# A change to a kernel

A Trainium2 kernel in raw Bass. Each change is traced through the code before it is run; then its result is given, and at the end why.

## The inputs

From the reference program:

~~~python
kernel_name = 'mk_seq_preln_d1_jaxref_r4_f90dc3'
~~~

The reference program's inputs, by name, type and shape:

~~~text
L0_attn_x: float32 [4, 1024, 256]
L0_attn_time_maa_k: float32 [1, 1, 256]
L0_attn_time_maa_v: float32 [1, 1, 256]
L0_attn_time_maa_r: float32 [1, 1, 256]
L0_attn_time_maa_g: float32 [1, 1, 256]
L0_attn_time_decay: float32 [16, 1]
L0_attn_time_faaaa: float32 [16, 1]
L0_attn_Wr: float32 [256, 256]
L0_attn_Wk: float32 [256, 256]
L0_attn_Wv: float32 [256, 256]
L0_attn_Wg: float32 [256, 256]
L0_attn_Wo: float32 [256, 256]
L0_attn_ln_w: float32 [256]
L0_attn_ln_b: float32 [256]
L0_ffn_gate_w: float32 [8, 256]
L0_ffn_w1: float32 [8, 256, 896]
L0_ffn_w2: float32 [8, 896, 256]
L0_ffn_w3: float32 [8, 256, 896]
~~~

## The kernel

This version passes the check below. Parts that the changes do not touch are left out, as marked.

~~~python
from contextlib import ExitStack
import numpy as np
import concourse.bass as bass
from concourse import mybir
F32 = mybir.dt.float32
F32R = mybir.dt.float32r
I32 = mybir.dt.int32
U32 = mybir.dt.uint32
ALU = mybir.AluOpType
ACT = mybir.ActivationFunctionType
AX_X = mybir.AxisListType.X
P = 128
B, T, C = 4, 1024, 256
NTOK = B * T
H = 16
N = C // H
KT = C // P
Q = P
TPS = 2
W = TPS * Q
STEPS = NTOK // W
SPB = T // W
HG = 4
NG = H // HG
GPS = TPS * NG
HPB = H // KT
# ... lines 27 to 55 left out
    def wait(self, eng, sem, per=1, more=0):
        v = self.count(per, more)
        if self.reg is None:
            if v > 0:
                eng.wait_ge(sem, v)
        else:
            assert per * (self.least + self.const) + more > 0
            eng.wait_ge(sem, v)
            if eng in At.alone:
                eng.sem_inc(At.alone[eng], 1)
    def valid(self, n):
        return self.reg is not None or 0 <= self.const < n
# ... lines 68 to 116 left out
def phase_a(nc, sb, ps, ctx, sem, ident, x, maa, decay_row, decay_ch, u_row, weights, lnw, lnb, gateT, disp, out,
# ... lines 118 to 133 left out
    dmask = sb("dmask", [P, H, Q])
    kdecay = sb("kdecay", [P, H])
    rdecay = sb("rdecay", [P, KT, Q])
# ... lines 137 to 140 left out
    lag_i = sb("lag_i", [P, Q], I32)
    empty_i = sb("empty_i", [P, ST // 2], I32)
    lag = sb("lag", [P, Q])
    col_i = sb("col_i", [P, Q], I32)
    colf = sb("colf", [P, Q])
    rest_i = sb("rest_i", [P, 1], I32)
    rest = sb("rest", [P, 1])
    iota_i = sb("iota_i", [P, E], I32)
    iota_e = sb("iota_e", [P, E])
    base_i = sb("base_i", [P, E], I32)
    base0 = sb("base0", [P, E])
    base = sb("base", [P, E])
    tok = sb("tok", [P, NTOK // P], I32)
    mhalf = sb("mhalf", [P, TPS])
    EH = ST // 2
    empty = wraw[0][:, 0:EH * ROW].rearrange("p (t c) -> p t c", c=ROW)
    mv1 = sb("mv1", [P, TPS, 2])
    st1 = sb("st1", [P, TPS, 6])
    var1 = sb("var1", [P, TPS])
    rstd1 = sb("rstd1", [P, TPS])
    xn = sb("xn", [P, TPS, C])
    xT = [sb(f"xT{k}", [P, KT, W + 1]) for k in range(2)]
    diff = sb("diff", [P, KT, W])
    mixed = [sb(f"mixed{k}", [P, KT, W]) for k in range(2)]
    mix_hi = [sb(f"mix_hi{k}", [P, KT, W], F32R) for k in range(4)]
    mix_lo = [sb(f"mix_lo{k}", [P, KT, W], F32R) for k in range(4)]
    rT = sb("rT", [P, KT, W])
    r_heads = sb("r_heads", [P, KT, HPB, W])
    r_dec = sb("r_dec", [P, KT, W])
    kT = sb("kT", [P, KT, W])
    k_dec = sb("k_dec", [P, TPS, C])
    v_pad = sb("v_pad", [P, TPS, H // 2, 4, N])
    gT = [sb(f"gT{k}", [P, KT, W]) for k in range(2)]
    attm = [sb(f"attm{k}", [P, HG, Q]) for k in range(4)]
    state = [sb(f"state{k}", [P, KT, P]) for k in range(2)]
    kvm = sb("kvm", [P, KT, P])
    ysq = sb("ysq", [P, KT, W])
    gvar = sb("gvar", [P, TPS * H])
    grstd = sb("grstd", [P, TPS, C])
    yn = sb("yn", [P, KT, W])
    nmean1 = sb("nmean1", [P, TPS])
    shift1 = sb("shift1", [P, TPS])
    nmean2 = sb("nmean2", [P, TPS])
    shift2 = sb("shift2", [P, TPS])
    z = sb("z", [P, KT, W])
    zg = sb("zg", [P, KT, W])
    x1 = [sb(f"x1_{k}", [P, TPS, C]) for k in range(2)]
    st2 = sb("st2", [P, TPS, 6])
    mv2 = sb("mv2", [P, TPS, 2])
    var2 = sb("var2", [P, TPS])
    rstd2 = sb("rstd2", [P, TPS])
    row = [sb(f"row{k}", [P, TPS, ROW]) for k in range(2)]
    x2T = sb("x2T", [P, KT, W])
    lmax = sb("lmax", [P, TPS])
    lsub = sb("lsub", [P, TPS, E])
    lexp = sb("lexp", [P, TPS, E])
    lsum = sb("lsum", [P, TPS])
    lrec = sb("lrec", [P, TPS])
    top = sb("top", [P, TPS, 8])
    topi = sb("topi", [P, TPS, 8], U32)
    topf = sb("topf", [P, TPS, 2])
    hot = [[sb(f"hot{k}_{r}", [P, TPS, E]) for k in range(2)] for r in range(2)]
    took = [sb(f"took{r}", [P, TPS, E]) for r in range(2)]
    before = [sb(f"before{r}", [P, TPS + 1, E]) for r in range(2)]
    over = sb("over", [P, TPS, E])
    slotf = sb("slotf", [P, TPS, E])
    pick = [sb(f"pick{k}", [P, TPS, E]) for k in range(2)]
    slot_k = sb("slot_k", [P, 2, TPS])
    slot_i = [sb(f"slot_i{k}", [P, 2, TPS], I32) for k in range(2)]
    mixt = sb("mixt", [P, KT, W])
    pX = ps("pX", [P, KT, W])
    pO = ps("pO", [P, 512])
    pK = ps("pK", [P, 512])
    pA = ps("pA", [P, KT, W])
# ... lines 215 to 220 stand in the diff
    pK_tok = pK[:, :].rearrange("p (t c) -> p t c", t=TPS)
    p_logit = pS[1][:, 0, 0:TPS * E].rearrange("p (t e) -> p t e", t=TPS)
    p_count = pS[0][:, 0, 0:TPS * E].rearrange("p (t e) -> p t e", t=TPS)
    p_total = pS[0][:, 0, TPS * E:(TPS + 1) * E]
    pA_tok = pA[:, :, :].rearrange("p a b -> p (a b)").rearrange("p (t c) -> p t c", t=TPS)
    p_kv = pA[:, :, :].rearrange("p a b -> p (a b)").rearrange("p (t k c) -> p t k c", t=TPS, k=KT)
    x_in = sem("x_in")
    const_in, late_in, decay_in = sem("const_in"), sem("late_in"), sem("decay_in")
    set_dve, set_pool, set_act = sem("set_dve"), sem("set_pool"), sem("set_act")
    empty_out = sem("empty_out")
    stat1_ready, rstd1_ready, xn_ready = sem("stat1_ready"), sem("rstd1_ready"), sem("xn_ready")
    xt_done, xT_ready = sem("xt_done"), sem("xT_ready")
    diff_ready = sem("diff_ready")
    mixed_ready, hi_ready, mix_ready = [[sem(f"{n}{k}") for k in range(4)] for n in ("mixed_ready", "hi_ready", "mix_ready")]
    w_hi_ready, w_lo_ready = sem("w_hi_ready"), sem("w_lo_ready")
    proj_done = [sem(f"proj_done{k}") for k in range(4)]
    rT_ready, kT_ready, v_ready, gT_ready = sem("rT_ready"), sem("kT_ready"), sem("v_ready"), sem("gT_ready")
    heads_ready, rdec_ready = sem("heads_ready"), sem("rdec_ready")
    kt_done, kdec_ready, kv_done, state_ready = sem("kt_done"), sem("kdec_ready"), sem("kv_done"), sem("state_ready")
    att_done, attm_ready, intra_done = sem("att_done"), sem("attm_ready"), sem("intra_done")
    ysq_ready, ssum_done, gvar_ready, yn_ready = sem("ysq_ready"), sem("ssum_done"), sem("gvar_ready"), sem("yn_ready")
    y_ready, grstd_ready, spread_done = sem("y_ready"), sem("grstd_ready"), sem("spread_done")
    z_ready, zg_ready, wo_done = sem("z_ready"), sem("zg_ready"), sem("wo_done")
    x1_ready, x1_out, stat2_ready, rstd2_ready = sem("x1_ready"), sem("x1_out"), sem("stat2_ready"), sem("rstd2_ready")
    xn2_ready, x2t_done, x2T_ready = sem("xn2_ready"), sem("x2t_done"), sem("x2T_ready")
    logit_done, lsub_ready, lexp_ready, took_ready = sem("logit_done"), sem("lsub_ready"), sem("lexp_ready"), sem("took_ready")
    count_done, slot_ready, sent = sem("count_done"), sem("slot_ready"), [sem(f"sent{k}") for k in range(2)]
    dve_chain, pool_chain = sem("dve_chain"), sem("pool_chain")
    taken_ready = sem("taken_ready")
    w_in = [sem(f"w_in{k}") for k in range(2)]
    whi_ready, wlo_ready = sem("whi_ready"), sem("wlo_ready")
    NCONST, NLATE = 1 + 4, 1 + 4
    x_view = x.rearrange("(s t p) c -> s p t c", t=TPS, p=P)
    out_view = out[0:NTOK, :].rearrange("(s t p) c -> s p t c", t=TPS, p=P)
    def walk(eng, step, before={}):
        for s in range(-1, SPB):
            if s in before:
                before[s]()
            step(At(s))
        with eng.Fori(SPB, STEPS - SPB + 1, SPB) as s0:
            for j in range(SPB):
                step(At(j, s0, SPB))
        for s in range(STEPS, STEPS + 3):
            if s in before:
                before[s]()
            step(At(s))
    with nc.Block() as block:
        @block.sync
        def _(sp):
            sp.dma_start(x_ring[:, 0], x_view[0]).then_inc(x_in, 16)
            sp.dma_start(maa_sb[:], maa).then_inc(const_in, 16)
            for k in range(5):
                sp.dma_start(w_in_sb[k], weights[k].rearrange("(k p) c -> p k c", p=P)).then_inc(const_in if k < 4 else late_in, 16)
            for dst, src in ((gate_sb, gateT.rearrange("(k p) e -> p k e", p=P)), (lnw_sb, lnw), (lnb_sb, lnb), (u_sb, u_row)):
                sp.dma_start(dst[:], src).then_inc(late_in, 16)
            sp.wait_ge(x_in, 16)
            sp.dma_start(x_ring[:, 1:], x_view[1:RING].rearrange("s p t c -> p s t c")).then_inc(x_in, 16)
            def clear_table(half):
                sp.wait_ge(set_pool, 4)
                for e in range(half * E // 2, (half + 1) * E // 2):
                    for h in range(2):
                        first = e * SLOTS + h * EH * P
                        sp.dma_start(disp[first:first + EH * P, :].rearrange("(p t) c -> p (t c)", p=P),
                                     empty.rearrange("p t c -> p (t c)")).then_inc(empty_out, 16)
            def step(s):
                front, post = s, s - 2
                if post.valid(STEPS):
                    post.wait(sp, x1_ready, 1, 1)
                    post.wait(sp, x1_out, 16)
                    q = post.count()
                    dst = out_view[q] if post.reg is None else out_view[bass.ds(q, 1)].rearrange("o p t c -> p (o t) c")
                    sp.dma_start(dst, x1[post.const % 2][:]).then_inc(x1_out, 16)
# ... lines 293 to 297 left out
                if front.valid(STEPS):
                    front.wait(sp, rT_ready, 1, 1)
                    front.wait(sp, att_done, GPS)
                    if front.const == 0 and front.reg is None:
                        sp.wait_ge(set_pool, 2)
                    for h in range(HPB):
                        sp.dma_start(r_heads[h * N:(h + 1) * N, :, h, :], rT[h * N:(h + 1) * N, :, :]).then_inc(heads_ready, 16)
# ... lines 305 to 313 left out
        def _(pool):
# ... lines 315 to 317 left out
            chain.add(nc.gpsimd.iota(lag_i[:], pattern=[[1, Q]], base=-1, channel_multiplier=-1))
            chain.add(nc.gpsimd.iota(col_i[:], pattern=[[1, Q]], base=0, channel_multiplier=0))
            chain.link(nc.gpsimd.iota(rest_i[:], pattern=[[0, 1]], base=Q - 1, channel_multiplier=-1))
            nc.gpsimd.affine_select(out=ident[:], in_=ones[:], compare_op=ALU.is_equal, fill=0.0,
                                    base=0, pattern=[[1, P]], channel_multiplier=-1).then_inc(set_pool, 1)
            nc.gpsimd.memset(r_heads[:], 0.0)
            nc.gpsimd.memset(v_pad[:], 0.0).then_inc(set_pool, 1)
            def tables():
# ... lines 326 to 340 left out
                nc.gpsimd.affine_select(out=dmask[:], in_=dmask[:], compare_op=ALU.is_gt, fill=0.0,
                                        base=0, pattern=[[0, H], [1, Q]], channel_multiplier=-1).then_inc(set_pool, 1)
# ... lines 343 to 358 left out
            def step(s):
# ... lines 360 to 390 left out
                if front.valid(STEPS):
                    front.wait(pool, hi_ready[3], 1, 1)
                    nc.gpsimd.tensor_tensor(mix_lo[3][:], mixt[:], mix_hi[3][:].bitcast(F32), ALU.subtract).then_inc(mix_ready[3], 1)
                    front.wait(pool, intra_done, GPS)
                    front.wait(pool, rT_ready, 1, 1)
                    nc.gpsimd.tensor_tensor(
                        r_dec[:].rearrange("p k (t i) -> p k t i", i=Q), rT[:].rearrange("p k (t i) -> p k t i", i=Q),
                        rdecay[:].unsqueeze(2).to_broadcast([P, KT, TPS, Q]), ALU.mult).then_inc(rdec_ready, 1)
# ... lines 399 to 412 left out
        def _(act):
# ... lines 414 to 419 left out
            for h in range(H):
                nc.scalar.activation(dmask[:, h, :], lag[:], ACT.Exp, scale=lam_row[:, h:h + 1])
# ... lines 422 to 424 left out
            nc.scalar.activation(sdecay[:], lam_ch[:], ACT.Exp, scale=float(Q)).then_inc(set_act, 1)
            def step(s):
# ... lines 427 to 458 left out
                if att.valid(STEPS):
                    att.wait(act, intra_done, GPS, GPS)
# ... lines 461 to 476 left out
                if front.valid(STEPS):
                    front.wait(act, proj_done[1], 1, 1)
                    front.wait(act, att_done, GPS)
                    nc.scalar.copy(kT[:], pB[:]).then_inc(kT_ready, 1)
# ... lines 481 to 484 left out
                if front.valid(STEPS):
                    front.wait(act, proj_done[2], 1, 1)
                    front.wait(act, intra_done, GPS)
# ... lines 488 to 497 left out
                        ins = nc.scalar.activation(z[:, k, :], yn[:, k, :], ACT.Identity,
                                                   scale=lnw_sb[:, k:k + 1], bias=lnb_sb[:, k:k + 1])
                    ins.then_inc(z_ready, 1)
            def first_high():
                for m in range(2):
                    act.wait_ge(w_in[m], 16)
                    for q in range(WP):
                        cut = slice(q * WPC, (q + 1) * WPC)
                        nc.scalar.copy(whi[m][:, cut], wraw[m][:, cut]).then_inc(whi_ready, 1)
            def weights_high():
                act.wait_ge(const_in, 16 * NCONST)
                for k in range(4):
                    if k == 2:
                        act.wait_ge(set_dve, 2)
                    nc.scalar.copy(w_hi[k][:], w_in_sb[k]).then_inc(w_hi_ready, 1)
            walk(act, step, {0: weights_high, STEPS: first_high})
        @block.vector
        def _(dve):
            chain = Chain(dve, dve_chain)
            dve.wait_ge(set_pool, 1)
            chain.link(nc.vector.tensor_copy(lag[:], lag_i[:]))
            chain.add(nc.vector.tensor_scalar(lag[:], lag[:], 0.0, None, ALU.max))
            chain.add(nc.vector.tensor_copy(colf[:], col_i[:]))
            chain.add(nc.vector.tensor_copy(rest[:], rest_i[:]))
            dve.wait_ge(set_act, 1)
            chain.add(nc.vector.tensor_scalar(lam_ch[:], lam_ch[:], 1.0e30, -1.0, ALU.min, ALU.mult))
            chain.sync()
            nc.vector.tensor_scalar(lam_row[:], lam_row[:], 1.0e30, -1.0, ALU.min, ALU.mult).then_inc(set_dve, 1)
            chain.add(nc.vector.memset(state[0][:], 0.0))
            chain.add(nc.vector.memset(before[0][:], 0.0))
            chain.reset()
            def center_v():
                dve.wait_ge(const_in, 16 * NCONST)
                dve.wait_ge(set_act, 2)
                wv4 = WV.rearrange("p k (h n) -> p (k h) n", n=N)
                chain.link(nc.vector.reduce_sum(vmean[:], wv4, axis=AX_X))
                chain.link(nc.vector.tensor_scalar(vmean[:], vmean[:], 1.0 / N, None, ALU.mult))
                nc.vector.tensor_tensor(wv4, wv4, vmean[:].unsqueeze(2).to_broadcast([P, KT * H, N]), ALU.subtract).then_inc(set_dve, 1)
                for k in range(4):
                    dve.wait_ge(w_hi_ready, k + 1)
                    nc.vector.tensor_tensor(w_lo[k][:], w_in_sb[k], w_hi[k][:].bitcast(F32), ALU.subtract).then_inc(w_lo_ready, 1)
                chain.reset()
            def bonus():
                dve.wait_ge(late_in, 16 * NLATE)
                dve.wait_ge(set_pool, 3)
                chain.add(nc.vector.tensor_copy(iota_e[:], iota_i[:]))
                chain.add(nc.vector.tensor_copy(base[:], base_i[:]))
                chain.add(nc.vector.tensor_copy(base0[:], base_i[:]))
                for h in range(H):
                    ins = nc.vector.scalar_tensor_tensor(dmask[:, h, :], ident[:], u_sb[:, h:h + 1], dmask[:, h, :],
                                                         ALU.mult, ALU.add)
                ins.then_inc(set_dve, 1)
                dve.wait_ge(set_dve, 3)
            def ln_stats(src, stats, mv):
                for t in range(TPS):
                    chain.add(nc.vector.bn_stats(stats[:, t, :], src[:, t, :]))
                chain.sync()
            def mixing(s, k):
                if k == 2:
                    s.wait(dve, mix_ready[0], 1, 1)
                else:
                    s.wait(dve, mix_ready[2 if k == 0 else 1])
                for c in range(KT):
                    ins = nc.vector.scalar_tensor_tensor(mixed[k % 2][:, c, :], diff[:, c, :], maa_sb[:, k, c:c + 1],
                                                         xT[s.const % 2][:, c, 1:], ALU.mult, ALU.add)
                ins.then_inc(mixed_ready[k], 1)
            def mixing_lo(s, k):
                s.wait(dve, hi_ready[k], 1, 1)
                nc.vector.tensor_tensor(mix_lo[k][:], mixed[k % 2][:], mix_hi[k][:].bitcast(F32), ALU.subtract).then_inc(mix_ready[k], 1)
            def step(s):
                nxt, front, att, post, send = s + 1, s, s - 1, s - 2, s - 3
                par_f, par_p, par_s = front.const % 2, post.const % 2, send.const % 2
                def mask_scores(g):
# ... lines 571 to 582 stand in the diff
                    att.wait(dve, state_ready, TPS, c)
                    chain.link(nc.vector.tensor_tensor(kvm[:], p_kv[:, c], blockdiag[:].unsqueeze(1).to_broadcast([P, KT, P]), ALU.mult))
                    for k in range(KT):
                        ins = nc.vector.scalar_tensor_tensor(new[:, k, :], old[:, k, :], sdecay[:, k:k + 1], kvm[:, k, :],
                                                             ALU.mult, ALU.add)
                    ins.then_inc(state_ready, 1)
                def route():
                    send.wait(dve, lexp_ready, 1, 1)
                    prob = row[par_s][:, :, C:C + E]
                    chain.link(nc.vector.reduce_sum(lsum[:], lexp[:], axis=AX_X))
                    chain.link(nc.vector.reciprocal(lrec[:], lsum[:]))
                    ts = send.count(TPS)
                    src = tok[:, ts:ts + TPS] if send.reg is None else tok[:, bass.ds(ts, TPS)]
                    chain.add(nc.vector.tensor_copy(row[par_s][:, :, ROW - 1].bitcast(I32), src))
                    chain.link(nc.vector.tensor_tensor(prob, lexp[:], lrec[:].unsqueeze(2).to_broadcast([P, TPS, E]), ALU.mult))
                    for t in range(TPS):
                        chain.add(nc.vector.max(top[:, t, :], prob[:, t, :]))
                    chain.sync()
                    for t in range(TPS):
                        chain.add(nc.vector.max_index(topi[:, t, :], top[:, t, :], prob[:, t, :]))
                    chain.sync()
                    chain.link(nc.vector.tensor_copy(topf[:], topi[:, :, 0:2]))
                    for k in range(2):
                        chain.add(nc.vector.tensor_tensor(hot[par_s][k][:], iota_e[:].unsqueeze(1).to_broadcast([P, TPS, E]),
                                                          topf[:, :, k:k + 1].to_broadcast([P, TPS, E]), ALU.is_equal))
                    chain.sync()
                    send.wait(dve, count_done)
                    chain.link(nc.vector.tensor_tensor(took[par_s][:], hot[par_s][0][:], hot[par_s][1][:], ALU.add))
                    chain.link(nc.vector.tensor_tensor(before[par_s][:, 1, :], before[par_s][:, 0, :], took[par_s][:, 0, :], ALU.add))
                    nc.vector.tensor_tensor(before[par_s][:, 2, :], before[par_s][:, 1, :], took[par_s][:, 1, :],
                                            ALU.add).then_inc(took_ready, 1)
                    following = before[1 - par_s][:, 0, :]
                    if send.const % SPB == SPB - 1:
                        chain.add(nc.vector.memset(following, 0.0))
                    else:
                        send.wait(dve, took_ready, 1, 1)
                        chain.add(nc.vector.tensor_copy(following, before[par_s][:, 2, :]))
                def slots():
                    send.wait(dve, count_done, 1, 1)
                    chain.add(nc.vector.tensor_scalar(over[:], p_count, float(CAP), DROP, ALU.is_gt, ALU.mult))
                    chain.link(nc.vector.tensor_tensor(slotf[:], p_count, base[:].unsqueeze(1).to_broadcast([P, TPS, E]), ALU.add))
                    if send.const % SPB == SPB - 1:
                        chain.link(nc.vector.scalar_tensor_tensor(base[:], p_total, float(CAP), base[:], ALU.min, ALU.add))
                    chain.link(nc.vector.tensor_tensor(slotf[:], slotf[:], over[:], ALU.add))
                    for k in range(2):
                        chain.add(nc.vector.tensor_tensor(pick[k][:], slotf[:], hot[par_s][k][:], ALU.mult))
                    chain.sync()
                    for k in range(2):
                        chain.add(nc.vector.reduce_sum(slot_k[:, k, :], pick[k][:], axis=AX_X))
                    chain.sync()
                    nc.vector.tensor_copy(slot_i[par_s][:], slot_k[:]).then_inc(slot_ready, 1)
                a, f, o, r = att.valid(STEPS), front.valid(STEPS), post.valid(STEPS), send.valid(STEPS)
                if r:
                    send.wait(dve, logit_done, 1, 1)
                    chain.link(nc.vector.reduce_max(lmax[:], p_logit, axis=AX_X))
                    nc.vector.tensor_tensor(lsub[:], p_logit, lmax[:].unsqueeze(2).to_broadcast([P, TPS, E]),
# ... lines 639 to 645 stand in the diff
                    else:
                        nxt.wait(dve, x_in, 16, 16 * (2 - RING + 1))
                    xa = x_ring[:, nxt.const % RING]
                    nxt.wait(dve, rstd1_ready)
                    for t in range(TPS):
                        chain.add(nc.vector.bn_stats(st1[:, t, :], xa[:, t, :]))
                    chain.sync()
                    for t in range(TPS):
                        ins = nc.vector.bn_aggr(mv1[:, t, :], st1[:, t, :])
                    ins.then_inc(stat1_ready, 1)
                if a:
                    mask_scores(0)
                    next_state(0)
                    mask_scores(1)
                if f:
                    xt = xT[par_f]
                    if front.const % SPB == 0:
                        chain.add(nc.vector.memset(xt[:, :, 0:1], 0.0))
                    else:
                        chain.add(nc.vector.tensor_copy(xt[:, :, 0:1], xT[1 - par_f][:, :, W:W + 1]))
                    front.wait(dve, xT_ready, 1, 1)
                    front.wait(dve, mixed_ready[3])
                    chain.sync()
                    nc.vector.tensor_tensor(diff[:], xt[:, :, 0:W], xt[:, :, 1:], ALU.subtract).then_inc(diff_ready, 1)
                if a:
                    mask_scores(2)
                if f:
                    front.wait(dve, diff_ready, 1, 1)
                    mixing(front, 0)
                if a:
                    mask_scores(3)
                if a:
                    next_state(1)
                if f:
                    mixing(front, 1)
                if a:
                    mask_scores(4)
                if f:
                    mixing_lo(front, 0)
                if o:
                    post.wait(dve, wo_done, 1, 1)
                    post.wait(dve, x1_out, 16, -16)
                    post.wait(dve, xn2_ready)
                    src = x_ring[:, post.const % RING]
                    nc.vector.tensor_tensor(x1[par_p][:], src, pO_tok, ALU.add).then_inc(x1_ready, 1)
                if a:
                    mask_scores(5)
                if o:
                    post.wait(dve, x1_ready, 1, 1)
                    post.wait(dve, rstd2_ready)
                    ln_stats(x1[par_p], st2, mv2)
# ... lines 697 to 702 stand in the diff
                    mask_scores(7)
                if f:
# ... lines 705 to 710 stand in the diff
                    att.wait(dve, ssum_done, 1, 1)
# ... lines 712 to 719 stand in the diff
                    nc.vector.tensor_tensor(yn[:], yn[:], pX[:], ALU.mult).then_inc(yn_ready, 1)
                if f and s.reg is None and s.const == 0:
                    bonus()
                if f:
                    front.wait(dve, kt_done, 1, 1)
                    front.wait(dve, kv_done)
                    nc.vector.tensor_tensor(k_dec[:].rearrange("p t (h n) -> p t h n", n=N),
                                            pK_tok.rearrange("p t (h n) -> p t h n", n=N),
                                            kdecay[:].unsqueeze(1).unsqueeze(3).to_broadcast([P, TPS, H, N]),
                                            ALU.mult).then_inc(kdec_ready, 1)
                if r and (a or f):
                    slots()
                chain.reset()
            walk(dve, step, {0: center_v, 2: lambda: dve.wait_ge(set_pool, 4)})
            nc.vector.tensor_tensor(taken[:], base[:], base0[:], ALU.subtract).then_inc(taken_ready, 1)
            dve.wait_ge(taken_ready, 1)
        @block.tensor
        def _(pe):
            pe.wait_ge(set_pool, 1)
            def project(s, k, dst):
                s.wait(pe, mix_ready[k], 1, 1)
                for m in range(KT):
                    for c in range(KT):
                        cut = slice(m * P, (m + 1) * P)
                        nc.tensor.matmul(dst[:, m, :], w_hi[k][:, c, cut], mix_hi[k][:, c, :], start=(c == 0), stop=False)
                        nc.tensor.matmul(dst[:, m, :], w_hi[k][:, c, cut], mix_lo[k][:, c, :], start=False, stop=False)
                        ins = nc.tensor.matmul(dst[:, m, :], w_lo[k][:, c, cut], mix_hi[k][:, c, :], start=False, stop=(c == KT - 1))
                ins.then_inc(proj_done[k], 1)
            def v_block(t, c):
                return v_pad[:, t, c * HPB // 2:(c + 1) * HPB // 2, 0:4:3, :]
            def group_norm(att, front):
                att.wait(pe, ysq_ready, 1, 1)
                if front.valid(STEPS):
                    front.wait(pe, xT_ready, 1, 1)
                att.wait(pe, yn_ready)
                heads = blockdiag[:].rearrange("p (h n) -> p h n", n=N)[:, :, 0]
                for t in range(TPS):
                    for k in range(KT):
                        ins = nc.tensor.matmul(p_sums[:, t, k * HPB:(k + 1) * HPB], ysq[:, k, t * Q:(t + 1) * Q], heads,
                                               start=True, stop=True)
                ins.then_inc(ssum_done, 1)
            def spread(att):
                att.wait(pe, grstd_ready, 1, 1)
                for t in range(TPS):
                    for k in range(KT):
                        ins = nc.tensor.transpose(pX[:, k, t * Q:(t + 1) * Q], grstd[:, t, k * P:(k + 1) * P], ident[:])
                ins.then_inc(spread_done, 1)
            def step(s):
                front, att, post, send = s, s - 1, s - 2, s - 3
                def count(send):
                    if send.valid(STEPS):
                        send.wait(pe, took_ready, 1, 1)
                        if att.valid(STEPS):
                            att.wait(pe, attm_ready, GPS, GPS)
                        send.wait(pe, slot_ready)
                        r = send.const % 2
                        cnt = pS[0][:, 0, 0:TPS * E]
                        nc.tensor.matmul(pS[0][:, 0, 0:(TPS + 1) * E], ones[:], before[r][:].rearrange("p t e -> p (t e)"), start=True, stop=False)
                        nc.tensor.matmul(cnt, tri[:], took[r][:].rearrange("p t e -> p (t e)"), start=False, stop=True).then_inc(count_done, 1)
                if s.reg is None and s.const == 1:
                    pe.wait_ge(late_in, 16 * NLATE)
                    pe.wait_ge(set_pool, 3)
                if not att.valid(STEPS) and not post.valid(STEPS):
                    count(send)
                if front.valid(STEPS):
                    front.wait(pe, xn_ready, 1, 1)
                    front.wait(pe, yn_ready, 1, -1)
                    front.wait(pe, xT_ready)
                    for t in range(TPS):
                        for c in range(KT):
                            ins = nc.tensor.transpose(pX[:, c, t * Q:(t + 1) * Q], xn[:, t, c * P:(c + 1) * P], ident[:])
                    ins.then_inc(xt_done, 1)
                if att.valid(STEPS):
                    att.wait(pe, kdec_ready, 1, 1)
                    att.wait(pe, v_ready, 1, 1)
                    for t in range(TPS):
                        for c in range(KT):
                            ins = nc.tensor.matmul(p_kv[:, t, c, :], k_dec[:, t, c * P:(c + 1) * P], v_block(t, c),
                                                   start=True, stop=True)
                    ins.then_inc(kv_done, 1)
                    att.wait(pe, y_ready)
                    att.wait(pe, rdec_ready, 1, 1)
                    att.wait(pe, kT_ready, 1, 1)
                    att.wait(pe, heads_ready, 16 * HPB, 16 * HPB)
                    def across(t):
                        att.wait(pe, state_ready, TPS, t)
                        for c in range(KT):
                            nc.tensor.matmul(pY[:, c, t * Q:(t + 1) * Q], state[t][:, c, :], r_dec[:, c, t * Q:(t + 1) * Q],
                                             start=(t == 0 and c == 0), stop=False, skip_group_check=True)
# ... lines 809 to 820 stand in the diff
                        att.wait(pe, attm_ready, GPS, g + 1)
                        for h in range(HG):
                            c, pos = divmod(q * HG + h, HPB)
                            ins = nc.tensor.matmul(pY[pos // 2 * 2 * N:(pos // 2 + 1) * 2 * N, c, t * Q:(t + 1) * Q],
# ... lines 825 to 835 stand in the diff
                    for t in range(TPS):
                        for c in range(KT):
                            ins = nc.tensor.matmul(pO_tok[:, t, :], zg[:, c, t * Q:(t + 1) * Q], WO[:, c, :],
                                                   start=(c == 0), stop=(c == KT - 1))
                    ins.then_inc(wo_done, 1)
                    if not att.valid(STEPS):
                        count(send)
                if att.valid(STEPS):
# ... lines 844 to 851 stand in the diff
                        pe.wait_ge(w_lo_ready, 4)
                    front.wait(pe, state_ready, TPS)
                    project(front, 0, pA)
                if att.valid(STEPS):
                    group_norm(att, front)
                if front.valid(STEPS):
                    front.wait(pe, gT_ready)
                    project(front, 1, pB)
                if post.valid(STEPS):
                    post.wait(pe, xn2_ready, 1, 1)
                    for t in range(TPS):
                        for c in range(KT):
                            ins = nc.tensor.transpose(pO_ch[:, c, t * Q:(t + 1) * Q], row[post.const % 2][:, t, c * P:(c + 1) * P], ident[:])
                    ins.then_inc(x2t_done, 1)
                if front.valid(STEPS):
                    front.wait(pe, mix_ready[2], 1, 1)
                    front.wait(pe, rT_ready, 1, 1)
                    for t in range(TPS):
                        for c in range(KT):
                            cut = slice(t * Q, (t + 1) * Q)
                            nc.tensor.matmul(pA_tok[:, t, :], mix_hi[2][:, c, cut], w_hi[2][:, c, :], start=(c == 0), stop=False)
                            nc.tensor.matmul(pA_tok[:, t, :], mix_hi[2][:, c, cut], w_lo[2][:, c, :], start=False, stop=False)
                            ins = nc.tensor.matmul(pA_tok[:, t, :], mix_lo[2][:, c, cut], w_hi[2][:, c, :], start=False, stop=(c == KT - 1))
                    ins.then_inc(proj_done[2], 1)
                if att.valid(STEPS):
                    count(send)
                    spread(att)
# ... lines 879 to 884 stand in the diff
                    ins.then_inc(kt_done, 1)
                    project(front, 3, pB)
                if post.valid(STEPS):
                    post.wait(pe, x2T_ready, 1, 1)
                    if att.valid(STEPS):
                        att.wait(pe, attm_ready, GPS, GPS)
                    for t in range(TPS):
                        for c in range(KT):
                            ins = nc.tensor.matmul(p_logit[:, t, :], x2T[:, c, t * Q:(t + 1) * Q], gate_sb[:, c, :],
                                                   start=(c == 0), stop=(c == KT - 1))
                    ins.then_inc(logit_done, 1)
            walk(pe, step)
def phase_b(nc, sb, ps, ctx, sem, ident, whi, wlo, wraw, w1, w2, w3, taken, disp, out):
    CW = max(n for _, n in CHUNKS) * P
    xtok = sb("xtok", [P, ST, ROW])
    xh = sb("xh", [P, KT, SLOTS], F32R)
    xl = sb("xl", [P, KT, SLOTS], F32R)
    weight = [sb(f"weight{k}", [P, ST]) for k in range(2)]
    index = [sb(f"index{k}", [P, ST], I32) for k in range(2)]
    gated = [sb(f"gated{k}", [P, CW]) for k in range(2)]
    hid = [sb(f"hid{k}", [P, CW]) for k in range(2)]
    hh = [sb(f"hh{k}", [P, FT, CW], F32R) for k in range(2)]
    hl = [sb(f"hl{k}", [P, FT, CW], F32R) for k in range(2)]
    NY = 4
    ysb = [sb(f"ysb{k}", [P, C]) for k in range(NY)]
    p1 = [ps(f"p1_{k}", [P, CW]) for k in range(2)]
    p3 = [ps(f"p3_{k}", [P, CW]) for k in range(2)]
    py = [ps(f"py{k}", [P, 512]) for k in range(2)]
    pt = [ps(f"pt{k}", [P, 512]) for k in range(2)]
    rows_in, rows_used = [sem(f"rows_in{k}") for k in range(3)], sem("rows_used")
    w_in = [sem(f"w_in{k}") for k in range(2)]
    whi_ready, wlo_ready = sem("whi_ready"), sem("wlo_ready")
    turned, xh_ready, xl_ready = sem("turned"), sem("xh_ready"), sem("xl_ready")
    weight_ready, index_ready = sem("weight_ready"), sem("index_ready")
    h_done, gated_ready, hid_ready = sem("h_done"), sem("gated_ready"), sem("hid_ready")
    hh_ready, hl_ready = sem("hh_ready"), sem("hl_ready")
    ffn_done, ysb_ready, ysb_clear = sem("ffn_done"), sem("ysb_ready"), sem("ysb_clear")
    added = [sem(f"added{k}") for k in range(NY)]
    HPE = NCH * FT
    TB = 2 * NCH - 1
    rows_view = disp.rearrange("(e t p) c -> e p t c", e=E, p=P)
    w_view = expert_views(w1, w3, w2)
    def row_of(view, e):
        i = e.count()
        return view[i] if e.reg is None else view[bass.ds(i, 1)].squeeze(0)
    def pair(e):
        u = e.const % 2
        return e - u, u
    def where_taken(eng, e, work, other):
        i = e.count()
        n = eng.value_load(taken[0:1, i:i + 1] if e.reg is None else taken[0:1, bass.ds(i, 1)])
        with eng.If(n > COMMON * P):
            work()
        with eng.Else():
            other()
    def pass_over(eng, e, *signals):
        for s, at, per, by in signals:
            e.wait(eng, s, per, at)
            eng.sem_inc(s, by)
    def run(eng, step):
        for e in range(2):
            step(At(e))
        with eng.Fori(2, E - 3, 2) as e0:
            for u in range(2):
                step(At(u, e0, 2))
        for e in range(E - 2, E):
            step(At(e))
    def banks():
        for c, (t0, n) in [*enumerate(CHUNKS)][1:] + [(0, CHUNKS[0])]:
            if n * P * KT <= 512:
                yield c, range(KT), range(t0, t0 + n)
            else:
# ... lines 957 to 1252 left out
    att = "L0_attn_"
# ... lines 1254 to 1272 left out
~~~

## The check

Each version is built for the chip and then run in the instruction-level simulator with its race detector on. The run must end, and the outputs must be finite and agree with the reference within bounds. A version can fail by a data race, a semaphore race, a deadlock, NaN or inf, wrong values, a read of memory that it has not written, or a refusal by the build. The simulator fills memory that was never written with NaN and refuses most reads of bytes that still belong to an earlier tile.

## Change 1, to the kernel above

~~~diff
--- before.py
+++ after.py
@@ -215,6 +215,8 @@
     pB = ps("pB", [P, KT, W])
     pS = [ps(f"pS{k}", [P, HG, Q]) for k in range(2)]
     pY = ps("pY", [P, KT, W])
+    SB = 3
+    p_score = [pS[0][:], pS[1][:], pK[:, :].rearrange("p (h i) -> p h i", h=HG)]
     p_sums = pX[:, 0, 0:TPS * H].rearrange("p (t h) -> p t h", t=TPS)
     pO_tok = pO[:, :].rearrange("p (t c) -> p t c", t=TPS)
     pO_ch = pO[:, :].rearrange("p (k w) -> p k w", k=KT)
@@ -571,12 +573,13 @@
                     att.wait(dve, att_done, GPS, g + 1)
                     att.wait(dve, intra_done, GPS, g - 3)
                     q = g % NG
-                    nc.vector.tensor_tensor(attm[g % 4][:], pS[g % 2][:], dmask[:, q * HG:(q + 1) * HG, :],
+                    nc.vector.tensor_tensor(attm[g % 4][:], p_score[g % SB], dmask[:, q * HG:(q + 1) * HG, :],
                                             ALU.mult).then_inc(attm_ready, 1)
                 def next_state(c):
                     last = c == TPS - 1
                     old, new = state[c], state[(c + 1) % 2]
                     if last and att.const % SPB == SPB - 1:
+                        att.wait(dve, state_ready, TPS, c)
                         nc.vector.memset(new[:], 0.0).then_inc(state_ready, 1)
                         return
                     att.wait(dve, kv_done, 1, 1)
@@ -639,7 +642,8 @@
                                             ALU.subtract).then_inc(lsub_ready, 1)
                     if not (a or f):
                         route()
-                        slots()
+                        if not o:
+                            slots()
                 if nxt.valid(STEPS):
                     if nxt.reg is None and nxt.const < RING:
                         dve.wait_ge(x_in, 32 if nxt.const else 16)
@@ -697,6 +701,8 @@
                     for t in range(TPS):
                         ins = nc.vector.bn_aggr(mv2[:, t, :], st2[:, t, :])
                     ins.then_inc(stat2_ready, 1)
+                    if r and not (a or f):
+                        slots()
                 if a:
                     mask_scores(6)
                 if a:
@@ -705,6 +711,8 @@
                     mixing_lo(front, 1)
                 if f:
                     mixing(front, 2)
+                if r and (a or f):
+                    route()
                 if f:
                     mixing_lo(front, 2)
                 if a:
@@ -712,8 +720,6 @@
                     att.wait(dve, grstd_ready)
                     chain.link(nc.vector.tensor_scalar(gvar[:], pX[:, 0, 0:TPS * H], 1.0 / N, GN_EPS, ALU.mult, ALU.add))
                     nc.vector.reciprocal(gvar[:], gvar[:]).then_inc(gvar_ready, 1)
-                if r and (a or f):
-                    route()
                 if a:
                     att.wait(dve, spread_done, 1, 1)
                     att.wait(dve, y_ready, 1, 1)
@@ -809,12 +815,12 @@
                     def scores(g):
                         t, q = divmod(g, NG)
                         c, h = divmod(q * HG, HPB)
-                        att.wait(pe, attm_ready, GPS, g - 1)
+                        att.wait(pe, attm_ready, GPS, g - SB + 1)
                         if g == 0 and send.valid(STEPS):
                             send.wait(pe, slot_ready)
                         if g == 1 and send.valid(STEPS):
                             send.wait(pe, lsub_ready, 1, 1)
-                        nc.tensor.matmul(pS[g % 2][:], kT[:, c, t * Q:(t + 1) * Q], r_heads[:, c, h:h + HG, t * Q:(t + 1) * Q],
+                        nc.tensor.matmul(p_score[g % SB], kT[:, c, t * Q:(t + 1) * Q], r_heads[:, c, h:h + HG, t * Q:(t + 1) * Q],
                                          start=True, stop=True).then_inc(att_done, 1)
                     def within(g):
                         t, q = divmod(g, NG)
@@ -825,11 +831,13 @@
                                                    v_pad[:, t, (q * HG + h) // 2, pos % 2 * 2:(pos % 2 + 1) * 2, :].rearrange("p a n -> p (a n)"),
                                                    attm[g % 4][:, h, :], start=False, stop=(g == GPS - 1 and h == HG - 1), skip_group_check=True)
                         ins.then_inc(intra_done, 1)
+                    LEAD = SB - 1
                     across(0)
-                    scores(0)
-                    for g in range(1, NG + 1):
+                    for g in range(LEAD):
                         scores(g)
-                        within(g - 1)
+                    for g in range(LEAD, NG + 1):
+                        scores(g)
+                        within(g - LEAD)
                 if post.valid(STEPS):
                     post.wait(pe, zg_ready, 1, 1)
                     post.wait(pe, x2T_ready)
@@ -844,8 +852,9 @@
                     across(1)
                     for g in range(NG + 1, GPS):
                         scores(g)
-                        within(g - 1)
-                    within(GPS - 1)
+                        within(g - LEAD)
+                    for g in range(GPS - LEAD, GPS):
+                        within(g)
                 if front.valid(STEPS):
                     if front.reg is None and front.const == 0:
                         pe.wait_ge(const_in, 16 * NCONST)
@@ -879,6 +888,8 @@
                 if front.valid(STEPS):
                     front.wait(pe, kT_ready, 1, 1)
                     front.wait(pe, kdec_ready)
+                    if att.valid(STEPS):
+                        att.wait(pe, attm_ready, GPS, GPS)
                     for t in range(TPS):
                         for c in range(KT):
                             ins = nc.tensor.transpose(pK_tok[:, t, c * P:(c + 1) * P], kT[:, c, t * Q:(t + 1) * Q], ident[:])
~~~

### Trace

Step 1. Hunks in order.
1. Adds `SB = 3` and `p_score` = pS[0], pS[1], pK viewed as [P, HG, Q] (4*128 = 512 fp32, one bank).
2. `mask_scores` reads `p_score[g % SB]` on Vector. `next_state` gains `att.wait(dve, state_ready, TPS, c)` before the memset at a batch's end.
3. The drain-only `slots()` runs early only if `not o`.
4. `slots()` for `o` and not (a or f) moves after the second-norm statistics.
5. `route()` for (a or f) moves up, after `mixing(front, 2)`.
6. The old place of `route()` goes.
7. PE `scores` writes `p_score[g % SB]`, waiting attm_ready at g - 2.
8. PE loop: LEAD = 2, `within` trails by two.
9. Tail: scores(5..7) with within(3..5), then within(6), within(7).
10. PE kt transposes into pK wait for attm_ready of att, GPS.

Step 2. PE score order. First part: across(0), scores(0), scores(1); then g=2,3,4: scores(2), within(0), scores(3), within(1), scores(4), within(2). Second part: across(1), scores(5), within(3), scores(6), within(4), scores(7), within(5), within(6), within(7). All eight of each, in order. Is across(1) before within for t=1 (g>=4)? within(3) is t=0 and comes after across(1), whose start is False because only t == 0 and c == 0 starts. Start clears bits over the whole 2 KiB bank at across(0), c=0; across(0) c=1 and across(1) overwrite fresh columns, and within adds. pY is 2*256 fp32, one bank. within(3) adds on t=0 columns already written by across(0). The sum is unaffected by order.

Step 3. Slot reuse. scores(g) waits attm_ready count GPS*att + g - 2. g=3 writes pS[0], last read by mask_scores(0); it waits for 1: right. g=4 → pS[1], needs mask 1, waits 2. g=5 → pK, needs mask 2, waits 3. g=7 → pS[1], needs mask 4, waits 5. For g=0 the wait is GPS*att - 2, pS[0], whose last score use in the previous step is g=6, mask 6 is count 7 of 8. GPS*att - 2 = 6 of the previous step's 8: less than 7. Is it covered otherwise? PE of the previous step waited attm_ready for g+1 in `within(7)`: 8 of 8, on the same PE queue. So all masks of the previous step are complete. g=0 at att=0 gives -2; `wait` skips when v <= 0; in the loop the assert holds with least >= 4.

Step 4. Other users of pS[0]: p_count and p_total by `count(send)`, read by `slots`. scores(0) waits slot_ready for send. `s.wait(eng, sem)` with per=1, more=0 means count = send index, i.e. the steps before send are finished. In PE step s the count(send) of step s comes later, and the earlier count is of send-1; slot_ready count send means send-1's slots are done. Closed. pS[1] is p_logit; scores(1) waits lsub_ready send+1. Logit of post at step s-1 is send at step s. `lsub` for send at step s is at the start of the Vector step. Closed for p_logit before scores(1). But p_score index: pS[0] used by g=0,3,6; pS[1] by 1,4,7; pK by 2,5. count(send) writes pS[0] after attm_ready GPS: all masks. Logits write pS[1] after attm_ready GPS. Both stay covered.

Step 5. pK. Who else uses it: kt transposes write pK_tok, read by Vector's k_dec with `kdec_ready`. scores(2) of att in step s writes pK while k_dec of front s-1 = att must have been read: PE waits `att.wait(pe, kdec_ready, 1, 1)` before the kv matmuls earlier in the step. Closed. The kt transposes of front then follow: PE waits attm_ready GPS for att, so mask 5's read is done. kt reading on Vector waits kt_done. Does any other code read or write pK? lines 215-220 are shown around; omitted lines of Act (427-497) could use pK_tok, e.g. kdec; the printed k_dec comes from Vector. Phase B uses its own ps. PSUM banks: pX, pO, pK, pA, pB, pS×2, pY = 8; no new bank.

Step 6. dve order with masks against PE. mask_scores(g) waits att_done g+1, and intra_done at g-3 for attm[g % 4]. mask(4) needs intra_done 1: within(0); attm[0] read by within(0). mask(7) needs within(3). PE: within(3) comes after scores(5) which waits mask 2. scores(4) waits mask 1; scores(5) waits mask 2, 3 done. Is there a cycle? scores(6) waits attm 4 (mask 3). within(4) waits attm 5 (mask 4), which needs within(0). scores(7) waits mask 4. within(5) waits mask 5; mask 5 sits on Vector after `o` x1 work.

Step 7. Vector between mask 4 and mask 5: `post.wait(dve, wo_done, 1, 1)`. PE issues WO after scores(4), within(2), and before across(1). within(2) waits mask 2; mask 2 on Vector comes after diff, which waits xT_ready of front, from PE's transposes at step start and a copy elsewhere. No dependence on later PE. WO waits zg_ready for post and x2T_ready; fine as before. Before the change, within(3) stood ahead of WO, now after; less is demanded earlier. mask 3 precedes next_state(1), which waits kv_done and state_ready TPS*att+1, from next_state(0). All satisfied.

Step 8. across(1) waits state_ready TPS*att + 1, from next_state(0). Fine. across(0) waits TPS*att, from the previous step's next_state(1). The new memset wait: `att.wait(dve, state_ready, TPS, c)` with c = 1: count 2*att + 1, incremented by next_state(0) on the same queue earlier. No deadlock. new = state[(1+1)%2] = state[0]; old reader of state[0]: next_state(0)'s scalar_tensor_tensor (reads state[0], write state[1]) finished by that wait. PE's across(0) reading state[0]: is it done before the memset? mask 3 waits att_done g+1=4, and scores(3) comes after across(0) on PE, and matmuls complete in program order, as the Trainium skill states for the tensor engine. Mask 0's wait on scores(0) likewise suffices. For next_state(0) writing state[1]: the previous PE reader is across(1) of att-1, earlier than its scores(5..7), whose masks were waited. Closed.

Step 9. Act waits: `front.wait(act, proj_done[1], 1, 1); front.wait(act, att_done, GPS)`: kT overwritten after all scores of att = front-1: count GPS*front. Fine, scores(7) is still the last reader. sp's r_heads waits the same. Pool's r_dec waits intra_done GPS*front: implies across done. v_pad likewise. intra_done now reaches 8 after within(7) on PE, which stands before project(front, 0): not moved past any PE wait on those. project(front,0,pA) waits state_ready TPS*front = both next_state of att; next_state(1) on Vector sits after mask 3 and mixing(front,0). mixing(front, 0) waits diff. Fine.

Step 10. Does mask 6 and 7 hang? mask 5 on Vector waits att_done 6: scores(5) needs mask 2. Then `o`: ln_stats, waits x1_ready, rstd2_ready. mask 6 waits scores(6) and intra_done 3: within(2). mask 7 waits scores(7) and within(3): within(3) needs attm 4 (mask 3). All free. PE within(7) waits mask 7. Good.

Step 11. `route()` moved before `mixing_lo(front, 2)`. Its waits: lexp_ready send+1 from Act (after lsub at Vector step start); count_done at send: count of send-1, issued by PE in the previous step; took_ready own increment. Where is lexp on Act? Left out; it needs lsub_ready and, possibly, other things in Act's order. The old place waited after ssum_done, and grstd; ssum_done follows PE group_norm after project(front,0). Does Act's lexp sit before something that needs mixing_lo(front,2)? Act copies of mixed 2 to mix_hi (hi_ready[2]) are needed by mixing_lo(front,2) itself, which follows route. If Act computes lexp after an op needing a later Vector product, e.g. gvar_ready (grstd is the Act's or Pool's), it hangs. In the old order route came after gvar's increment but before yn; the new order places it before mixing_lo(2) and gvar. So a deadlock needs Act to do lexp after proj_done[2] (needs mix_ready[2]) or after the rstd of gvar. Those Act lines are left out (427-458, 461-476); the printed pieces show att.valid intra_done, kT copy on proj_done[1], then the proj_done[2] block. Lexp's place cannot be seen.

Step 12. PE side of route: count(send) waits took_ready send+1, after project of v. count_done then feeds slots at the Vector step end, which still stands last for (a or f). spread waits grstd_ready. PE before count: proj 2 waits mix_ready[2], mixing_lo(2) after route: no wait on count from route for this send. Good. Data in route: before[par_s], row[par_s], hot[par_s], took[par_s]. hot[par_s] was read by slots of send-2, chained. took[par_s] read by PE count of send-2: count_done at send covers send-1 and earlier. `following` = before[1-par_s][0] read by count of send-1: waited. row[par_s] tail columns: the DMA sent of send-2 reads row; the row write for post elsewhere; prob write in row[par_s][C:C+E] beyond xn2. row for send was filled at the previous step. Was send-2's DMA finished before? Who waits `sent` is left out, on the xn2 writer for the same buffer, which precedes logit and hence lsub. Closed by the chain.

Step 13. Chain correctness where route is inserted. mixing(front, 2) does not use chain; route begins with reduce_sum linked. Its chain.add ends unsynced (following). Then mixing_lo and the gvar `chain.link`. gvar is unrelated. Does the final `before[..]` copy get synced before the next route? Chain.link includes the count presumably; the gvar link and slots' links follow, and send.wait(took_ready) covers others. In steps where r is true and a is false but f true, impossible. `base` is not used in `route()`. mixed[0] (k=2 → mixed[0]): mixing(2) writes it, mixing_lo(2) reads after hi_ready[2], unaffected by time.

Step 14. Drain step. STEPS=16? 4096/256 = 16. walk tail s=16,17,18. s=16: att=15 valid, post 14, send 13: a true, ordinary. s=17: att=16 invalid, post=15 valid, send=14: route early, then slots after ln_stats of post. s=18: send=15, o false: slots early. PE at s=17: count runs in the post block after WO, `if not att.valid: count(send)`. Vector old order: slots before x1 work. WO waits zg_ready post and x2T_ready; count waits took_ready, after route early: fine. slots then wait count_done after wo_done: same PE order. At s=17 x1 waits wo_done, ready. ln stats waits x1_ready, rstd2_ready at post. Then stat2, then slots. PE after count: x2t transposes wait xn2_ready from Act/Pool, from stat2_ready. logits: p_logit pS[1] write, lsub done? post's logits write pS[1] at s=17 while lsub of send 14 read it at step start; is it ordered? x2T_ready of post follows stat2, after lsub on Vector queue; the read of lsub completes since lexp waits lsub and route follows. Closed. Pool's dispatch waits slot_ready of 14; does Pool or Act issue its wait on slot_ready before xn2 of post? Vector slots no longer precede x1 but its needs (count_done) come from PE. If Pool waits slot_ready before producing something needed by Vector's x1 or ln_stats (zg: ready of post 15 needed by wo): zg may be Pool's in step s=17, with send's dispatch before or after. If Pool dispatched send before zg, then PE's WO → count → slots would have hung in the old code too, since count follows WO there. xn2_ready(post) at x1 wait is only the previous. So Pool's order cannot add a hang except rstd2, and rstd2_ready waited is post-count, earlier steps. Closed.

Step 15. `pO_tok` etc. untouched. chain state at slots after bn_aggr: mv2 unrelated. chain.reset at step end.

Step 16. group_norm and `p_sums` in pX; spread writes pX after grstd_ready; unaffected by route. Moving route ahead of gvar only delays. New PE wait at kt: attm GPS*att+8, already met by within(7). First step s=0: att invalid, skipped; in s=1, scores(2) writes pK after kdec_ready(0).

Step 17. Bank conflicts: pK read by Vector mask 2 against PE: PE writes pS others. kt transpose writes with start flags; scores start=True on the full bank. PE fp32 transpose to pK and matmul: data fully overwritten. Operand shapes: p_score[2] [P,4,128] on Vector, one PSUM input with dmask in SBUF: legal.

Step 18. Race on attm: mask g writes attm[g%4] after intra_done GPS*att + g-3. g=0: -3 relative: previous step's within(4) (count 5): 8-3 = 5, right. g=3: 8: within(7). Right.

Step 19. Weighing. Every printed reuse closes: the riskiest new access, the score in pK, is closed by `kdec_ready` before and the new attm wait at the transposes. The remaining doubt is Act's unseen place for lexp against the earlier `route()`, which would hang if it followed proj_done[2]. Nothing printed shows that, so the forecast is a pass.

Verdict before the run: it passes the check (chance of passing: 80 in 100).

### Result

The version passed the check.

## Why change 1 passed

A near version failed with a data race:

~~~text
RaceCondition: Single-core race (core 0)
WRITE(state0) without proper synchronization with prior op READ(state0) which is DVE instruction #946, but this WRITE is only synchronized with DVE instructions through #945.
Prior Instruction I-2385 : DVE TensorScalarPtr wait:S[dve_chain]>=2 out=[dt.float32@state1_set:[[256, 128], [1, 128]]] in=[dt.float32@state0_set:[[256, 128], [1, 128]], dt.float32@sdecay_set:[[2, 128], [1, 1]], dt.float32@kvm_set:[[256, 128], [1, 128]]] op0=AluOpType.mult reverse0=False op1=AluOpType.add reverse1=False apply_transpose=False is_tensor_scalar_addr=False is_scalar_tensor_tensor=True is_tensor_tensor_scan=False negate_second_output=False 
[cut]
~~~

From that version to this one:

~~~diff
--- before.py
+++ after.py
@@ -580,4 +580,5 @@
                     old, new = state[c], state[(c + 1) % 2]
                     if last and att.const % SPB == SPB - 1:
+                        att.wait(dve, state_ready, TPS, c)
                         nc.vector.memset(new[:], 0.0).then_inc(state_ready, 1)
                         return
~~~

The easiest place to break is the batch-end memset in `next_state(1)`, which writes `state[0]`. `next_state(0)` reads that tile on the same engine.

Before the change, `scores(3)` waited `attm_ready` at `g - 1` = 2, so `mask_scores(1)` had finished. That product stands after `next_state(0)` on Vector. `mask_scores(3)` waits for `scores(3)`, so the memset inherited the order. With `g - SB + 1` and SB = 3 the wait is 1, which is `mask_scores(0)`, issued before `next_state(0)`. The inherited order is gone.

Where front is valid, `front.wait(dve, diff_ready, 1, 1)` still stands between them. At the drain step s = 16 (att = 15, front invalid) it is absent, so the near version's race is likely there; the message does not give the step.

The message names a read of `state0_set` with `sdecay_set` and `kvm_set`, writing `state1_set`: the update in `next_state(0)`. The write was ordered only through #945, likely the linked `kvm` product. The one added line, `att.wait(dve, state_ready, TPS, c)` with c = 1, waits for that update's own increment. The rule comes from the message: program order on Vector does not order the pair. The Vector engine page warns only of the other direction, that its DRAIN does not make a same-engine read-after-write safe; this pair is a write after a read, so the message alone supports it.

The trace in hindsight. The forecast was right. Step 8 decided it: it took the new wait as count 2*att + 1 and closed the read of `state[0]` with it. It did not say that `g - SB + 1` had removed the earlier order, nor that the drain step lacks the `diff_ready` wait; that is a gap rather than an error. Steps 11 and 12 rested on left-out lines: the place of `lexp` on the Act engine and the wait on `sent`. Step 14 guessed at the order on Pool. The pass settles, for the simulator, that the earlier `route()` does not hang and that the `pK` reuse raises no race; the chip was not run.

To carry over. When a cross-engine wait is loosened to let one engine run further ahead, look for same-engine pairs that were ordered only through that wait, especially in drain steps where other waits drop out.
